# A change to a kernel

A Trainium2 kernel in raw Bass for eight cores. Each change is traced through the code before it is run; then its result is given, and at the end why.

## The inputs

From the reference program:

~~~python
kernel_name = 'mk_recurrent_d1_jaxref_2048_693f77'
~~~

The reference program's inputs, by name, type and shape, before any split over the cores:

~~~text
L0_attn_u: float32 [8, 2048, 2048]
L0_attn_W_in: float32 [10272, 2048]
L0_attn_W_out: float32 [2048, 4096]
L0_ffn_w1: float32 [8192, 2048]
L0_ffn_b1: float32 [8192]
L0_ffn_ln_g: float32 [8192]
L0_ffn_ln_b: float32 [8192]
L0_ffn_w2: float32 [2048, 8192]
L0_ffn_b2: float32 [2048]
~~~

## The kernel

This version passes the check below. Parts that the changes do not touch are left out, as marked.

~~~python
import numpy as np
from contextlib import ExitStack
import concourse.bass as bass
import concourse.mybir as mybir
from concourse.bass_utils import run_bass_kernel_spmd
F32 = mybir.dt.float32
BF16 = mybir.dt.bfloat16
F8 = mybir.dt.float8e4
AF = mybir.ActivationFunctionType
ALU = mybir.AluOpType
AX = mybir.AxisListType
MAGIC = 12582912.0
SC_ATT = 0.08838834764831845
NEG_HALF = -0.5
EPS = 1e-5
T, D, DI = 2048, 2048, 8192
NT, ND = 16, 16
# ... lines 18 to 20 left out
def build_nc():
    nc = bass.Bass("TRN2", target_bir_lowering=False)
    ctx = ExitStack()
    def inp(name, shape, dtype=F32):
        return nc.dram_tensor(name, shape, dtype, kind="ExternalInput").ap()
    def scr(name, shape, dtype):
        return nc.dram_tensor(name, shape, dtype, kind="Internal").ap()
    x_h = inp("x", [T, D])
    wv_h = inp("wv", [128, ND * 1024])
    wkq_h = inp("wkq", [10, 128, ND * 512])
    wout_h = inp("woutT", [4096, D])
    w1_h = inp("w1T", [D, DI])
    w2_h = inp("w2T", [DI, D])
    b1_h = inp("b1", [1, DI])
    g2_h = inp("lng", [1, DI])
    bb2_h = inp("lnb", [1, DI])
    b2_h = inp("b2", [1, D])
    cos_h = inp("cosT", [128, T])
    sin_h = inp("sinT", [128, T])
    tri_h = inp("trimask", [128, 1024])
    id_h = inp("ident", [128, 128])
    y_h = nc.dram_tensor("y", [T, D], F32, kind="ExternalOutput").ap()
    xq1_sc = scr("xq1_sc", [NT, 128, D], BF16)
    q_sc = scr("q_sc", [NKV, 128, NT, 4, 128], BF16)
    at_sc = scr("at_sc", [NT, 128, 4096], BF16)
    s_sc = scr("s_sc", [NT, 128, D], BF16)
    h_sc = scr("h_sc", [NT, 128, DI], F32)
    xq2_sc = scr("xq2_sc", [NT, 128, DI], BF16)
    w1t_sc = scr("w1t_sc", [8, 128, ND * 1024], F8)
# ... lines 50 to 57 stand in the diff
            sems[name] = ctx.enter_context(nc.semaphore(name))
        return sems[name]
    def sb(stack, name, shape, dtype, **kw):
        return stack.enter_context(nc.sbuf_tensor(name, shape, dtype, **kw))
    def pst(stack, name, shape, dtype):
        return stack.enter_context(nc.psum_tensor(name, shape, dtype))
    cpool = sb(ctx, "cpool", [128, 4], F32)
    nc.const_aps.register(F32, SC_ATT, cpool[:, 0:1])
    nc.const_aps.register(F32, NEG_HALF, cpool[:, 1:2])
# ... lines 67 to 72 stand in the diff
    c1c = sb(ctx, "c1c", [128, NT], F32)
    c2i = sb(ctx, "c2i", [128, 32], F32)
# ... lines 75 to 85 stand in the diff
    wv = sb(pa, "wv_sb", [128, ND * 1024], BF16)
    xld = [sb(pa, f"xld{j}", [128, D], F32) for j in range(3)]
# ... lines 88 to 94 stand in the diff
    pTq = [pst(pa, f"pTq{j}", [128, 1024], BF16) for j in range(2)]
    pV = [pst(pa, f"pV{j}", [128, 512], F32) for j in range(4)]
    pa.close()
    k_fm = sb(kv_ctx, "k_fm", [128, NKV * T], BF16, side="right")
    p2 = ExitStack()
# ... lines 100 to 106 stand in the diff
    pPr = [pst(p2, f"pPr{j}", [128, 1024], F32) for j in range(4)]
    p2.close()
    xn_ctx.close()
    p3 = ExitStack()
    qbuf = [sb(p3, f"qbuf{j}", [128, 4096], BF16) for j in range(2)]
    Pp = [sb(p3, f"Pp{j}", [128, 1024], BF16) for j in range(2)]
# ... lines 113 to 120 stand in the diff
    p3.close()
    kv_ctx.close()
    po = ExitStack()
    wob = [sb(po, f"wob{j}", [128, 32 * 512], BF16, side="right")
           for j in range(1)]
    pf = ExitStack()
    xq1b = sb(pf, "xq1b", [128, ND * T], BF16)
    w1b = [sb(pf, f"w1b{j}", [128, ND * 1024], F8) for j in range(2)]
    b1b = [sb(pf, f"b1b{j}", [128, 1024], F32) for j in range(2)]
# ... lines 130 to 137 stand in the diff
    pf.close()
    wob.append(sb(po, "wob1", [128, 32 * 512], BF16, side="right"))
    at = [sb(po, f"at{j}", [128, 4096], BF16) for j in range(3)]
    sst = [sb(po, f"sst{j}", [128, 512], BF16) for j in range(2)]
    gjunk = sb(po, "gjunk", [128, 2048], F8)
    gb2 = [sb(po, f"gb2{j}", [128, 4096], F32) for j in range(2)]
# ... lines 144 to 153 left out
    w2r = sb(pm, "w2r", [128, NOC * D], F8)
    x2q = [sb(pm, f"x2q{j}", [128, NOC * 128], BF16) for j in range(2)]
    b2bc = sb(pm, "b2bc", [128, D], F32)
    mz = [sb(pm, f"mz{j}", [128, D], F32) for j in range(2)]
    xcb = sb(pm, "xcb", [128, D], F32)
    scb = sb(pm, "scb", [128, D], BF16)
# ... lines 160 to 162 left out
        e.drain().then_inc(S("bar"), 1)
        e.wait_ge(S("bar"), 5 * k)
    def A_sync(s):
        def xload(i):
            if i >= 3:
                s.wait_ge(S("a_q"), i - 2)
# ... lines 169 to 195 stand in the diff
        def cols(i):
            b0 = 12 * (i % 2)
            return lambda k: stc[:, b0 + k:b0 + k + 1]
        def stats(i):
            c, bu = cols(i), xld[i % 3]
            v.wait_ge(S(f"a_x{i % 3}"), 16 * (i // 3 + 1))
# ... lines 202 to 208 left out
            v.tensor_scalar_add(c(VEPS), c(VAR), EPS).then_inc(S("a_var"), 1)
        def turned_q(i):
            xq_v = xqst[:].rearrange("p (dc t) -> p dc t", dc=ND)
# ... lines 212 to 221 left out
        for i in range(NT):
            c, bu = cols(i), xld[i % 3]
            v.wait_ge(S("a_inv"), i + 1)
            v.tensor_scalar(bu[:], bu[:], c(MU), c(INV), ALU.subtract,
                            ALU.mult)
# ... lines 227 to 230 left out
            v.tensor_scalar_add(c(M2E), c(M2E), EPS).then_inc(S("a_xn"), 1)
            v.reduce_max(c(MX), bu[:], AX.X, apply_absolute_value=True)
            v.wait_ge(S("a_rst"), i + 1)
            v.drain()
            m1 = m1c[:, i:i + 1]
            v.tensor_mul(m1, c(RST), c(MX))
            v.drain()
            v.tensor_scalar_max(m1, m1, EPS)
# ... lines 239 to 249 left out
            v.tensor_scalar(xqbf[:], bu[:], MAGIC, MAGIC, ALU.add,
                            ALU.subtract).then_inc(S("a_q"), 1)
        turned_q(NT - 1)
        barrier(v, 1)
    def A_act(s):
# ... lines 255 to 257 left out
        xn_v = xn_fm[:].rearrange("p (dc t) -> p dc t", dc=ND)
        def turned_x(i):
            for g in range(2):
                s.wait_ge(S("a_tn"), 2 * i + g + 1)
                s.copy(xn_v[:, g * 8:(g + 1) * 8, i * 128:(i + 1) * 128],
                       pTx[g][:].rearrange("p (j t) -> p j t", j=8)
                       ).then_inc(S("a_en"), 1)
        v_v = v_km[:].rearrange("p (kvh t) -> p kvh t", kvh=NKV)
        def v_out(i):
            for k in range(2):
                s.wait_ge(S("a_vmm"), 2 * i + k + 1)
                s.copy(v_v[:, 4 * k:4 * k + 4, i * 128:(i + 1) * 128],
# ... lines 270 to 281 stand in the diff
            s.activation(c(LNV), c(VEPS), AF.Ln)
            s.drain()
            s.activation(c(INV), c(LNV), AF.Exp,
                         scale=NEG_HALF).then_inc(S("a_inv"), 1)
            s.wait_ge(S("a_xn"), i + 1)
            s.activation(c(LNM), c(M2E), AF.Ln)
            s.drain()
            s.activation(c(RST), c(LNM), AF.Exp,
                         scale=NEG_HALF).then_inc(S("a_rst"), 1)
            if i >= 2:
                s.wait_ge(S("a_tn"), 2 * (i - 1))
            s.copy(xnbf[i % 2][:], bu[:]).then_inc(S("a_bf"), 1)
            s.wait_ge(S("a_qs"), i + 1)
# ... lines 295 to 304 stand in the diff
        for i in range(NT - 4, NT):
            v_out(i)
        barrier(s, 1)
    def A_pe(t):
        def turn_q(i):
            t.wait_ge(S("a_q"), i + 1)
            for g in range(2):
                if i >= 1:
                    t.wait_ge(S("a_eq"), 2 * (i - 1) + g + 1)
                for j in range(8):
                    dc = g * 8 + j
                    ins = t.transpose(pTq[g][:, j * 128:(j + 1) * 128],
                                      xqbf[:, dc * 128:(dc + 1) * 128],
                                      identb[:])
# ... lines 319 to 325 stand in the diff
                if u >= 4:
                    t.wait_ge(S("a_vev"), u - 3)
                for dc in range(ND):
                    ins = t.matmul(pV[u % 4][:],
                                   xn_fm[:, dc * T + i * 128:
                                         dc * T + (i + 1) * 128],
                                   wv[:, dc * 1024 + k * 512:
                                      dc * 1024 + (k + 1) * 512],
                                   start=(dc == 0), stop=(dc == ND - 1))
# ... lines 335 to 346 left out
                ins.then_inc(S("a_tn"), 1)
            if i >= 1:
                turn_q(i - 1)
            if i >= 3:
                proj_v(i - 3)
        turn_q(NT - 1)
# ... lines 353 to 359 stand in the diff
        g.wait_ge(S("a_st"), 16 * NT)
        barrier(g, 1)
# ... lines 362 to 389 stand in the diff
                for nb in range(2):
                    ins = t.matmul(
                        pPr[u % 4][:, nb * 512:(nb + 1) * 512],
                        wpr[b % 2][:, dc * 512 + h * 128:
                                   dc * 512 + (h + 1) * 128],
                        xn_fm[:, dc * T + tb * 1024 + nb * 512:
                              dc * T + tb * 1024 + (nb + 1) * 512],
                        start=(dc == 0), stop=(dc == ND - 1))
            ins.then_inc(S("p_mm"), 1)
        barrier(t, 2)
    def P_vec(v):
        v.wait_ge(S("rope_ld"), 32)
        for u in range(80):
            b, h, tb = u // 8, (u % 8) // 2, u % 2
            ps = pPr[u % 4]
            sl = slice(tb * 1024, (tb + 1) * 1024)
            if b < 2:
                kvh = b * 4 + h
                dst = k_fm[:, kvh * T + tb * 1024:kvh * T + (tb + 1) * 1024]
            else:
                dst = qstg[u % 2][:]
            v.wait_ge(S("p_mm"), u + 1)
            if u >= 18:
                v.wait_ge(S(f"p_st{u % 2}"), 16 * ((u - 16) // 2))
            v.drain()
            v.tensor_mul(a32[:], ps[:], cosT[:, sl])
            v.tensor_mul(b32[0:64, :], ps[64:128, :], ssT[0:64, sl])
            v.tensor_mul(b32[64:128, :], ps[0:64, :], ssT[64:128, sl])
            v.drain()
# ... lines 419 to 426 stand in the diff
                                                     qt=8)
                        ).then_inc(S(f"p_st{u % 2}"), 16)
# ... lines 429 to 574 stand in the diff
            s.dma_start(out=qbuf[qt % 2][:].rearrange("p (kvh f) -> p kvh f",
                                                      kvh=NKV),
# ... lines 577 to 588 stand in the diff
            qb = qbuf[qt % 2]
            if kt == 0 and kvp == 0:
                t.wait_ge(S(f"f_q{qt % 2}"), 16 * (qt // 2 + 1))
            if g >= 2:
                t.wait_ge(S("f_exp"), g - 1)
            for j in range(2):
                kvh = 2 * kvp + j
                ins = t.matmul(pS[g % 2][:, j * 512:(j + 1) * 512],
                               k_fm[:, kvh * T + kt * 128:
                                    kvh * T + (kt + 1) * 128],
                               qb[:, kvh * 512:(kvh + 1) * 512],
                               start=True, stop=True)
            ins.then_inc(S("f_s"), 1)
        def attend(a, kt):
            qt, kvp = blocks[a]
# ... lines 604 to 609 stand in the diff
                t.matmul(pAV[:, j * 512:(j + 1) * 512],
                         v_km[:, (kvh * 16 + kt) * 128:
                              (kvh * 16 + kt + 1) * 128],
                         Pp[g % 2][:, j * 512:(j + 1) * 512],
                         start=(kt == 0), stop=(kt == qt))
            for j in range(2):
                ins = t.matmul(pZ[:, j * 512:(j + 1) * 512], ones_bf[:],
                               Pp[g % 2][:, j * 512:(j + 1) * 512],
                               start=(kt == 0), stop=(kt == qt))
            ins.then_inc(S("f_av"), 1)
        for a, (qt, kvp) in enumerate(blocks):
            for kt in range(qt + 1):
                scores(a, kt)
                if kt >= 1:
                    attend(a, kt - 1)
# ... lines 625 to 630 stand in the diff
            v.tensor_tensor(pS[g % 2][:], pS[g % 2][:], tri2[:],
                            ALU.add).then_inc(S("f_mask"), 1)
            v.wait_ge(S("f_zr"), a + 1)
            if a >= 2:
# ... lines 635 to 643 stand in the diff
                g = step0[a] + kt
                if kt == qt:
                    s.wait_ge(S("f_mask"), a + 1)
                else:
                    s.wait_ge(S("f_s"), g + 1)
                if g >= 2:
                    s.wait_ge(S("f_av"), g - 1)
                s.activation(Pp[g % 2][:], pS[g % 2][:], AF.Exp,
                             scale=SC_ATT).then_inc(S("f_exp"), 1)
            s.wait_ge(S("f_av"), step0[a] + qt + 1)
            s.activation(zl[:], pZ[:], AF.Ln)
            s.drain()
            if a >= 1:
# ... lines 657 to 737 stand in the diff
            v.wait_ge(S(f"w2_st{c % 2}"), 16 * (c // 2))
        v.tensor_single_scalar(tb[:], buf[:], wsc[:, 4:5], ALU.is_lt,
                               saturate=False)
        v.drain()
        v.scalar_tensor_tensor(tb[:], buf[:], wsc[:, 3:4], tb[:], ALU.is_gt,
# ... lines 743 to 749 stand in the diff
        def w1_block(bp):
            if bp >= 2:
                s.wait_ge(S("h_mm"), (bp - 1) * NT)
                s.wait_ge(S("h_ev"), (bp - 1) * NT)
            s.dma_start(out=w1b[bp % 2][:], in_=w1t_sc[bp]
                        ).then_inc(S(f"h_w{bp % 2}"), 16)
            s.dma_start(out=b1b[bp % 2][:],
                        in_=b1_h[0, bp * 1024:(bp + 1) * 1024]
                        .partition_broadcast(128)
                        ).then_inc(S(f"h_b{bp % 2}"), 16)
# ... lines 760 to 762 left out
                        .rearrange("p (qt f) -> p qt f", qt=4),
                        in_=xq1_sc[4 * q:4 * q + 4].rearrange(
                            "qt d f -> d qt f")
                        ).then_inc(S(f"h_x{q}"), 16)
        w1_block(1)
        n = 0
# ... lines 769 to 779 stand in the diff
    def H_pe(t):
        for u in range(NUH):
            bp, qt = u // NT, u % NT
            if qt == 0:
                t.wait_ge(S(f"h_w{bp % 2}"), 16 * (bp // 2 + 1))
            if bp == 0 and qt % 4 == 0:
# ... lines 786 to 791 stand in the diff
                                   xq1b[:, qt * D + dc * 128:
                                        qt * D + (dc + 1) * 128],
                                   w1b[bp % 2][:, dc * 1024 + nb * 512:
                                               dc * 1024 + (nb + 1) * 512],
                                   start=(dc == 0), stop=(dc == ND - 1))
            ins.then_inc(S("h_mm"), 1)
        barrier(t, 4)
    def H_vec(v):
        def stats(b):
            v.wait_ge(S("h_gl"), 4 * (b + 1))
            for i in range(4):
                u = 4 * b + i
                bp, qt = u // NT, u % NT
                for nb in range(2):
                    k = (qt * 16 + bp * 2 + nb) * 6
# ... lines 807 to 810 left out
        for u in range(NUH):
            bp, qt = u // NT, u % NT
            b, i = u // 4, u % 4
            if qt == 0:
                v.wait_ge(S(f"h_b{bp % 2}"), 16 * (bp // 2 + 1))
            if i == 0 and b >= 2:
                v.wait_ge(S(f"h_st{b % 2}"), 16 * (b // 2))
                v.drain()
            v.wait_ge(S("h_mm"), u + 1)
            v.scalar_tensor_tensor(abuf[b % 2][:, i * 1024:(i + 1) * 1024],
                                   pF[u % 4][:], c1c[:, qt:qt + 1],
                                   b1b[bp % 2][:],
# ... lines 823 to 831 stand in the diff
        v.drain()
        for qt in range(NT):
            v.bn_aggr(agg[:, 2 * qt:2 * qt + 2],
                      hst[:, qt * 96:(qt + 1) * 96])
        v.drain()
        ag_v = agg[:].rearrange("p (qt k) -> p k qt", k=2)
        v.tensor_copy(mv[:, 0:16], ag_v[:, 0, :])
        v.tensor_scalar_add(mv[:, 16:32], ag_v[:, 1, :],
                            EPS).then_inc(S("h_var"), 1)
        while c < 64:
# ... lines 842 to 844 left out
    def H_act(s):
        c = 0
        for b in range(NBAT):
            ab = abuf[b % 2]
            for i in range(4):
                s.wait_ge(S("h_ev"), 4 * b + i + 1)
                s.activation(ab[:, i * 1024:(i + 1) * 1024],
                             ab[:, i * 1024:(i + 1) * 1024], AF.Silu)
            s.drain()
            for i in range(4):
# ... lines 855 to 864 stand in the diff
        s.activation(mv[:, 16:32], mv[:, 16:32], AF.Exp,
                     scale=NEG_HALF).then_inc(S("h_inv"), 1)
        barrier(s, 4)
    def H_pool(g):
        g.dma_start(out=wob[0][:].rearrange("p (h o) -> p h o", h=32),
                    in_=wout_h[:, 0:512].rearrange("(h p) o -> p h o", p=128)
                    ).then_inc(S("o_w0"), 16)
        def h_store(b):
            bp, qg = b // 4, b % 4
            g.wait_ge(S("h_gl"), 4 * (b + 1))
            g.dma_start(out=h_sc[4 * qg:4 * qg + 4, :,
                                 bp * 1024:(bp + 1) * 1024].rearrange(
                                     "q p o -> p q o"),
                        in_=abuf[b % 2][:].rearrange("p (q o) -> p q o", q=4)
# ... lines 879 to 891 stand in the diff
            c += 1
        for j in range(2):
            g.wait_ge(S(f"h_st{j}"), 16 * (NBAT // 2))
            g.wait_ge(S(f"w2_st{j}"), 16 * 32)
        g.wait_ge(S("h_inv"), 1)
        g.dma_start(out=mv_sc[:, :], in_=mv[:]).then_inc(S("h_mv"), 16)
        g.wait_ge(S("h_mv"), 16)
        barrier(g, 4)
    NS = 32
# ... lines 901 to 907 left out
    def O_load(s, u):
        s.dma_start(out=at[u % 3][:], in_=at_sc[u % NT]
                    ).then_inc(S(f"o_a{u % 3}"), 16)
    def G_sync(s):
# ... lines 912 to 919 left out
        for j, row in enumerate((g2_h, bb2_h)):
# ... lines 921 to 924 left out
        for k in range(1, NS):
            G_load(s, k)
        barrier(s, 5)
    def G_pe(t):
# ... lines 929 to 954 left out
        for k in range(NS - 3, NS):
# ... lines 956 to 958 left out
    def G_vec(v):
# ... lines 960 to 962 left out
        def affine(k):
            a, qt, th = ga[k % 3], k // 2, k % 2
            v.wait_ge(S(f"g_h{k % 3}"), 16 * (k // 3 + 1))
            v.scalar_tensor_tensor(a[:], a[:],
                                   mv2[:, th * 32 + qt:th * 32 + qt + 1],
                                   gb2[0][:], ALU.subtract, ALU.mult)
            v.drain()
            v.scalar_tensor_tensor(a[:], a[:],
                                   mv2[:, th * 32 + 16 + qt:
                                       th * 32 + 17 + qt],
                                   gb2[1][:], ALU.mult, ALU.add
                                   ).then_inc(S("g_y"), 1)
        def peak(k):
            v.drain()
            v.reduce_max(sc(k, 1), ga[k % 3][:], AX.X,
                         apply_absolute_value=True)
        def fold(k):
# ... lines 980 to 982 left out
            v.tensor_tensor(sc(k, 0), sc(k, 0), gs2[:, k % 2:k % 2 + 1],
                            ALU.add)
# ... lines 985 to 987 left out
            v.tensor_tensor(gst[:, b0 + 4:b0 + 5], sc(k, 0), sc(k, 2),
                            ALU.add)
            v.tensor_tensor(sc(k, 5), sc(k, 1), sc(k, 3), ALU.max)
            v.drain()
            v.tensor_scalar(sc(k, 4), sc(k, 4), 1.0 / DI, EPS, ALU.mult,
                            ALU.add).then_inc(S("g_ex"), 1)
        def scales(k):
            v.wait_ge(S("g_rst"), k + 1)
            v.tensor_scalar(sc(k, 5), sc(k, 5), sc(k, 6), EPS, ALU.mult,
# ... lines 997 to 999 left out
            v.tensor_scalar(c2i[:, cc:cc + 1], sc(k, 5), wsc[:, 5:6],
                            1.0 / 127.0, ALU.mult, ALU.mult)
            v.reciprocal(sc(k, 5), sc(k, 5))
            v.drain()
            v.tensor_scalar(sc(k, 7), sc(k, 6), sc(k, 5), 127.0, ALU.mult,
                            ALU.mult).then_inc(S("g_qs"), 1)
        def level(k):
# ... lines 1007 to 1009 left out
            v.tensor_single_scalar(gxq[k % 2][:], ga[k % 3][:], MAGIC,
                                   ALU.subtract).then_inc(S("g_xq"), 1)
# ... lines 1012 to 1015 left out
        for k in range(NS):
# ... lines 1017 to 1024 left out
        fold(NS - 1)
        level(NS - 2)
        scales(NS - 1)
        level(NS - 1)
        barrier(v, 5)
    def G_act(s):
# ... lines 1031 to 1033 left out
        def o_out(u):
# ... lines 1035 to 1037 left out
            s.copy(sst[u % 2][:], pO[u % 4][:]).then_inc(S("o_ev"), 1)
            if u + 3 < 64:
                O_load(s, u + 3)
        def turned(k):
# ... lines 1042 to 1044 left out
            for g in range(4):
                s.wait_ge(S("g_tr"), 4 * k + g + 1)
                s.copy(x2_v[:, :, :, 8 * g:8 * g + 8],
                       pT[g][:].rearrange("p (j t h) -> p t h j", j=8, h=2)
                       ).then_inc(S("g_te"), 1)
        def square(k):
# ... lines 1051 to 1054 left out
            s.activation(gjunk[:], ga[k % 3][:, 0:2048], AF.Square, saturate=False,
                         accum_out=sc(k, 0))
            s.drain()
            s.activation(gjunk[:], ga[k % 3][:, 2048:4096], AF.Square, saturate=False,
                         accum_out=gs2[:, k % 2:k % 2 + 1]
# ... lines 1060 to 1072 left out
        for k in range(NS):
# ... lines 1074 to 1086 left out
        rsq(NS - 1)
        shift(NS - 1)
        while u < 64:
            o_out(u)
            u += 1
        for k in range(NS - 3, NS):
            turned(k)
        barrier(s, 5)
    def G_pool(g):
# ... lines 1096 to 1107 left out
        def q_store(k):
            g.wait_ge(S("g_te"), 4 * (k + 1))
            g.dma_start(out=xq2_sc[k // 2, :, (k % 2) * 4096:
                                   (k % 2 + 1) * 4096],
                        in_=x2st[k % 2][:]).then_inc(S(f"g_st{k % 2}"), 16)
# ... lines 1113 to 1129 stand in the diff
        g.wait_ge(S("g_c2"), 16)
        for j in range(2):
            g.wait_ge(S(f"g_st{j}"), 16 * 16)
        for j in range(2):
            g.wait_ge(S(f"o_st{j}"), 16 * 32)
# ... lines 1135 to 1149 left out
        for qt in range(2, NT):
            acts(qt)
    def M_pe(t):
        for qt in range(NT):
# ... lines 1154 to 1157 left out
            for oc in range(NOC):
                if qt == 0 and oc % 4 == 0:
                    t.wait_ge(S(f"m_w{oc // 4}"), 16)
                for db in range(4):
                    ins = t.matmul(pM[2 * (qt % 2) + db // 2][
                                       :, (db % 2) * 512:(db % 2 + 1) * 512],
                                   x2_v[:, oc],
                                   w2r[:, oc * D + db * 512:
                                       oc * D + (db + 1) * 512],
# ... lines 1167 to 1169 left out
    def M_vec(v):
        v.wait_ge(S("m_c2"), 32)
        v.wait_ge(S("m_b2"), 16)
        for qt in range(NT):
# ... lines 1174 to 1176 left out
            for k in range(2):
                v.wait_ge(S("m_mm"), 2 * qt + k + 1)
                v.scalar_tensor_tensor(z[:, k * 1024:(k + 1) * 1024],
# ... lines 1180 to 1182 left out
                                       ALU.mult, ALU.add
# ... lines 1184 to 1191 left out
        for qt in range(NT):
# ... lines 1193 to 1203 left out
        for qt in range(NT):
# ... lines 1205 to 1260 left out
    ctx.close()
    return nc
def _rope_tables():
# ... lines 1264 to 1269 left out
    cos = np.cos(emb).astype(np.float32).T.copy()
    sin = np.sin(emb).astype(np.float32).T.copy()
    ss = sin.copy()
    ss[0:64] = -sin[0:64]
    return np.ascontiguousarray(cos), np.ascontiguousarray(ss)
def kernel(L0_attn_u, L0_attn_W_in, L0_attn_W_out, L0_ffn_w1, L0_ffn_b1,
# ... lines 1276 to 1278 left out
    wv = np.ascontiguousarray(
        w_in[4096:5120].reshape(1024, ND, 128).transpose(2, 1, 0)
        .reshape(128, ND * 1024))
    wkq = np.ascontiguousarray(
        w_in[5120:10240].reshape(10, 512, ND, 128).transpose(0, 3, 2, 1)
        .reshape(10, 128, ND * 512))
# ... lines 1285 to 1288 left out
    b1 = np.asarray(L0_ffn_b1, dtype=np.float32).reshape(1, DI)
    lng = np.asarray(L0_ffn_ln_g, dtype=np.float32).reshape(1, DI)
    lnb = np.asarray(L0_ffn_ln_b, dtype=np.float32).reshape(1, DI)
    b2 = np.asarray(L0_ffn_b2, dtype=np.float32).reshape(1, D)
# ... lines 1293 to 1299 left out
    for i in range(nb):
        in_maps.append(dict(
            x=np.ascontiguousarray(np.asarray(L0_attn_u[i],
                                              dtype=np.float32)),
            wv=wv, wkq=wkq, woutT=woutT, w1T=w1T, w2T=w2T, b1=b1, lng=lng,
# ... lines 1305 to 1310 left out
~~~

## The check

Each version is built for the chip and then run in the instruction-level simulator with its race detector on. The run must end, and the outputs must be finite and agree with the reference within bounds. A version can fail by a data race, a semaphore race, a deadlock, NaN or inf, wrong values, a read of memory that it has not written, or a refusal by the build. The simulator fills memory that was never written with NaN and refuses most reads of bytes that still belong to an earlier tile.

## Change 1, to the kernel above

~~~diff
--- before.py
+++ after.py
@@ -50,8 +50,6 @@
     w2t_sc = scr("w2t_sc", [128, NOC, D], F8)
     mv_sc = scr("mv_sc", [128, 32], F32)
     c2_sc = scr("c2_sc", [128, 32], F32)
-    wfold_sc = scr("wfold_sc", [2, 32], F32)
-    wrep_sc = scr("wrep_sc", [2, 128, 3], F32)
     sems = {}
     def S(name):
         if name not in sems:
@@ -67,6 +65,7 @@
     nc.const_aps.register(F32, -1.0, cpool[:, 2:3])
     nc.const_aps.register(F32, MAGIC, cpool[:, 3:4])
     ones_bf = sb(ctx, "ones_bf", [128, 128], BF16)
+    ones_f = sb(ctx, "ones_f", [128, 128], F32)
     identb = sb(ctx, "identb", [128, 128], BF16)
     identf = sb(ctx, "identf", [128, 128], F32)
     m1c = sb(ctx, "m1c", [128, NT], F32)
@@ -75,11 +74,11 @@
     c2c = sb(ctx, "c2c", [128, NT], F32)
     mv = sb(ctx, "mv", [128, 32], F32)
     wsc = sb(ctx, "wsc", [128, 8], F32)
-    srow = sb(ctx, "srow_w", [1, 96], F32)
     wacc = sb(ctx, "wacc", [128, 8], F32)
+    w1part = sb(ctx, "w1part", [128, 64], F32)
+    w2part = sb(ctx, "w2part", [128, 64], F32)
     kv_ctx = ExitStack()
     v_km = sb(kv_ctx, "v_km", [128, NKV * T], BF16, side="right")
-    tri2 = sb(kv_ctx, "tri2", [128, 1024], F32, side="right")
     xn_ctx = ExitStack()
     xn_fm = sb(xn_ctx, "xn_fm", [128, ND * T], BF16)
     pa = ExitStack()
@@ -88,7 +87,7 @@
     xnbf = [sb(pa, f"xnbf{j}", [128, D], BF16) for j in range(2)]
     xqbf = sb(pa, "xqbf", [128, D], BF16)
     xqst = sb(pa, "xqst", [128, D], BF16)
-    wstg = [sb(pa, f"wstg{j}", [128, 1024], F32) for j in range(2)]
+    w1a = [sb(pa, f"w1a{j}", [128, 2048], F32) for j in range(2)]
     bnst = sb(pa, "bnst", [128, 24], F32)
     stc = sb(pa, "stc", [128, 2 * 12], F32)
     pTx = [pst(pa, f"pTx{j}", [128, 1024], BF16) for j in range(2)]
@@ -100,7 +99,7 @@
     wpr = [sb(p2, f"wpr{j}", [128, ND * 512], BF16) for j in range(2)]
     cosT = sb(p2, "cosT_sb", [128, T], F32)
     ssT = sb(p2, "ssT_sb", [128, T], F32)
-    wst2 = [sb(p2, f"wst2{j}", [128, 1024], F32) for j in range(3)]
+    w1p = [sb(p2, f"w1p{j}", [128, 2048], F32) for j in range(2)]
     a32 = sb(p2, "a32", [128, 1024], F32)
     b32 = sb(p2, "b32", [128, 1024], F32)
     qstg = [sb(p2, f"qstg{j}", [128, 1024], BF16) for j in range(2)]
@@ -113,8 +112,10 @@
     zl = sb(p3, "zl", [128, 1024], F32)
     zr = sb(p3, "zr", [128, 1024], F32)
     atile = [sb(p3, f"atile{j}", [128, 1024], BF16) for j in range(2)]
-    wch1 = [sb(p3, f"wch1_{j}", [128, DI], F32) for j in range(2)]
-    tern1 = [sb(p3, f"tern1_{j}", [128, DI], F8) for j in range(2)]
+    tri2 = sb(p3, "tri2", [128, 1024], F32)
+    wch1 = [sb(p3, f"wch1_{j}", [128, 4096], F32) for j in range(2)]
+    tern1 = [sb(p3, f"tern1_{j}", [128, 4096], F8) for j in range(2)]
+    w1lt = [sb(p3, f"w1lt_{j}", [128, 4096], BF16) for j in range(2)]
     pS = [pst(p3, f"pS{j}", [128, 1024], F32) for j in range(2)]
     pAV = pst(p3, "pAV", [128, 1024], F32)
     pZ = pst(p3, "pZ", [128, 1024], F32)
@@ -130,8 +131,6 @@
     abuf = [sb(pf, f"abuf{j}", [128, 4096], F32) for j in range(2)]
     wch2 = [sb(pf, f"wch2_{j}", [128, D], F32) for j in range(2)]
     tern2 = [sb(pf, f"tern2_{j}", [128, D], F8) for j in range(2)]
-    wjunk = sb(pf, "wjunk", [128, D], BF16)
-    wpart = sb(pf, "wpart", [128, 64], F32)
     hst = sb(pf, "hst", [128, NT * 96], F32)
     agg = sb(pf, "agg", [128, 2 * NT], F32)
     pF = [pst(pf, f"pF{j}", [128, 1024], F32) for j in range(4)]
@@ -169,27 +168,20 @@
             s.dma_start(out=xld[i % 3][:],
                         in_=x_h[i * 128:(i + 1) * 128, :]
                         ).then_inc(S(f"a_x{i % 3}"), 16)
-        def wload(n):
-            if n >= 2:
-                s.wait_ge(S("a_cast"), n - 1)
-            s.dma_start(out=wstg[n % 2][:],
-                        in_=wv_h[:, n * 1024:(n + 1) * 1024]
-                        ).then_inc(S(f"a_w{n % 2}"), 16)
         xload(0)
         s.dma_start(out=identf[:], in_=id_h[:, :]).then_inc(S("ident_ld"), 16)
         xload(1)
-        wload(0)
-        wload(1)
         xload(2)
-        for n in range(2, ND):
-            wload(n)
-        s.dma_start(out=tri2[:], in_=tri_h[:, :]).then_inc(S("const_ld"), 16)
         for i in range(3, NT):
             xload(i)
-        s.wait_ge(S("const_ld"), 16)
+            for n in range(2 * (i - 3), 2 * (i - 2)):
+                if n >= 2:
+                    s.wait_ge(S("w1_sum"), n - 1)
+                w1_piece(s, w1a[n % 2], n)
         barrier(s, 1)
     def A_vec(v):
         v.memset(ones_bf[:], 1.0)
+        v.memset(ones_f[:], 1.0)
         v.memset(cpool[:, 0:1], SC_ATT)
         v.memset(cpool[:, 2:3], -1.0)
         v.memset(cpool[:, 1:2], NEG_HALF).then_inc(S("const_v"), 1)
@@ -270,12 +262,7 @@
                        pV[(2 * i + k) % 4][:].rearrange("p (j t) -> p j t",
                                                         j=4)
                        ).then_inc(S("a_vev"), 1)
-        def cast(n):
-            s.wait_ge(S(f"a_w{n % 2}"), 16 * (n // 2 + 1))
-            s.copy(wv[:, n * 1024:(n + 1) * 1024], wstg[n % 2][:]
-                   ).then_inc(S("a_cast"), 1)
         s.wait_ge(S("const_v"), 1)
-        n = 0
         for i in range(NT):
             c, bu = cols(i), xld[i % 3]
             s.wait_ge(S("a_var"), i + 1)
@@ -295,10 +282,9 @@
             s.mul(bu[:], bu[:], c(QS)).then_inc(S("a_tqs"), 1)
             if i >= 1:
                 turned_x(i - 1)
-            for k in range(6):
-                if n < ND:
-                    cast(n)
-                    n += 1
+            if i >= 3:
+                for n in range(2 * (i - 3), 2 * (i - 2)):
+                    w1_sum(s, w1a[n % 2], n)
             if i >= 4:
                 v_out(i - 4)
         turned_x(NT - 1)
@@ -319,7 +305,8 @@
                 ins.then_inc(S("a_tq"), 1)
         def proj_v(i):
             if i == 0:
-                t.wait_ge(S("a_cast"), ND)
+                for n in range(4):
+                    t.wait_ge(S(f"a_w{n}"), 16)
             t.wait_ge(S("a_en"), 2 * (i + 1))
             for k in range(2):
                 u = 2 * i + k
@@ -353,7 +340,21 @@
         for i in range(NT - 3, NT):
             proj_v(i)
         barrier(t, 1)
+    def w1_piece(s, buf, n):
+        c, k = n // 4, n % 4
+        src = (w1_h[c * 128:(c + 1) * 128, k * 2048:(k + 1) * 2048]
+               if n < 64 else w2_h[(n - 64) * 128:(n - 63) * 128, :])
+        s.dma_start(out=buf[:], in_=src).then_inc(S(f"w1_in{n % 2}"), 16)
+    def w1_sum(s, buf, n):
+        s.wait_ge(S(f"w1_in{n % 2}"), 16 * (n // 2 + 1))
+        s.activation(buf[:], buf[:], AF.Abs,
+                     accum_out=(w1part if n < 64 else w2part)[
+                         :, n % 64:n % 64 + 1]).then_inc(S("w1_sum"), 1)
     def A_pool(g):
+        for n in range(4):
+            g.dma_start(out=wv[:, n * 4096:(n + 1) * 4096],
+                        in_=wv_h[:, n * 4096:(n + 1) * 4096]
+                        ).then_inc(S(f"a_w{n}"), 16)
         for i in range(NT):
             g.wait_ge(S("a_eq"), 2 * (i + 1))
             g.dma_start(out=xq1_sc[i], in_=xqst[:]).then_inc(S("a_st"), 16)
@@ -362,28 +363,20 @@
     def P_sync(s):
         s.dma_start(out=cosT[:], in_=cos_h[:, :]).then_inc(S("rope_ld"), 16)
         s.dma_start(out=ssT[:], in_=sin_h[:, :]).then_inc(S("rope_ld"), 16)
-        for n in range(80):
-            b, k = n // 8, n % 8
-            if n >= 3:
-                s.wait_ge(S("p_cast"), n - 2)
-            s.dma_start(out=wst2[n % 3][:],
-                        in_=wkq_h[b, :, k * 1024:(k + 1) * 1024]
-                        ).then_inc(S(f"p_w{n % 3}"), 16)
+        for n in range(26, 128):
+            if n >= 28:
+                s.wait_ge(S("w1_sum"), n - 1)
+            w1_piece(s, w1p[n % 2], n)
         barrier(s, 2)
     def P_act(s):
-        for n in range(80):
-            b, k = n // 8, n % 8
-            s.wait_ge(S(f"p_w{n % 3}"), 16 * (n // 3 + 1))
-            if b >= 2:
-                s.wait_ge(S("p_mm"), 8 * (b - 1))
-            s.copy(wpr[b % 2][:, k * 1024:(k + 1) * 1024], wst2[n % 3][:]
-                   ).then_inc(S("p_cast"), 1)
+        for n in range(26, 128):
+            w1_sum(s, w1p[n % 2], n)
         barrier(s, 2)
     def P_pe(t):
         for u in range(80):
             b, h, tb = u // 8, (u % 8) // 2, u % 2
             if u % 8 == 0:
-                t.wait_ge(S("p_cast"), 8 * (b + 1))
+                t.wait_ge(S(f"p_w{b % 2}"), 16 * (b // 2 + 1))
             if u >= 4:
                 t.wait_ge(S("p_rope"), u - 3)
             for dc in range(ND):
@@ -419,8 +412,18 @@
             v.tensor_add(dst, a32[:], b32[:]).then_inc(S("p_rope"), 1)
         barrier(v, 2)
     def P_pool(g):
+        def wkq_block(b):
+            if b >= 2:
+                g.wait_ge(S("p_mm"), 8 * (b - 1))
+            g.dma_start(out=wpr[b % 2][:], in_=wkq_h[b]
+                        ).then_inc(S(f"p_w{b % 2}"), 16)
+        wkq_block(0)
+        wkq_block(1)
+        wkq_block(2)
         for u in range(16, 80):
             b, h, tb = u // 8, (u % 8) // 2, u % 2
+            if u % 8 == 0 and b + 1 < 10:
+                wkq_block(b + 1)
             g.wait_ge(S("p_rope"), u + 1)
             g.dma_start(out=q_sc[b - 2, :, tb * 8:(tb + 1) * 8, h, :],
                         in_=qstg[u % 2][:].rearrange("p (qt t) -> p qt t",
@@ -429,146 +432,31 @@
         for j in range(2):
             g.wait_ge(S(f"p_st{j}"), 16 * 32)
         barrier(g, 2)
-    WN = (16,)
-    WF = (DI,)
-    WELEM = (D * DI,)
-    W_H = (w1_h,)
-    WCH = (wch1,)
-    WTN = (tern1,)
-    def w_load(s, wi, n):
-        nch, F = WN[wi], WF[wi]
-        c = n % nch
-        if n >= 2:
-            s.wait_ge(S(f"w{wi}_used"), n - 1)
-        s.dma_start(out=WCH[wi][n % 2][:, 0:F],
-                    in_=W_H[wi][c * 128:(c + 1) * 128, :]
-                    ).then_inc(S(f"w{wi}_ld{n % 2}"), 16)
-    def w_stat(v, wi, c):
-        F = WF[wi]
-        if c == 0:
-            v.memset(wacc[:, wi:wi + 1], 0.0)
-        v.wait_ge(S(f"w{wi}_ld{c % 2}"), 16 * (c // 2 + 1))
+    def w_scale(v, wi, tot, elems):
+        v.tensor_scalar(wacc[:, 4:5], tot, 1.0 / elems, EPS, ALU.mult,
+                        ALU.max)
         v.drain()
-        v.tensor_reduce(wacc[:, 2 + wi:3 + wi], WCH[wi][c % 2][:, 0:F], AX.X,
-                        ALU.add, apply_absolute_value=True)
+        v.tensor_scalar_mul(wsc[:, 3 * wi:3 * wi + 1], wacc[:, 4:5], 0.5)
+        v.tensor_scalar_mul(wsc[:, 3 * wi + 1:3 * wi + 2], wacc[:, 4:5], -0.5)
+        v.tensor_scalar_mul(wsc[:, 3 * wi + 2:3 * wi + 3], wacc[:, 4:5], 1.0)
         v.drain()
-        v.tensor_add(wacc[:, wi:wi + 1], wacc[:, wi:wi + 1],
-                     wacc[:, 2 + wi:3 + wi]).then_inc(S(f"w{wi}_used"), 1)
-    def w_scales_vec(v, wi):
-        col, SB = 4 + 2 * wi, 48 * wi
-        r = srow[0:1, :]
-        v.drain()
-        v.tensor_copy(wacc[:, col:col + 1],
-                      wacc[:, wi:wi + 1]).then_inc(S(f"w{wi}_fold"), 1)
-        for k, h in enumerate((64, 32)):
-            v.wait_ge(S(f"w{wi}_half"), 16 * (k + 1))
-            v.drain()
-            v.tensor_tensor(wacc[0:h, col:col + 1], wacc[0:h, col:col + 1],
-                            wacc[0:h, col + 1:col + 2],
-                            ALU.add).then_inc(S(f"w{wi}_fold"), 1)
-        v.wait_ge(S(f"w{wi}_row"), 32)
-        v.drain()
-        v.reduce_sum(r[:, SB + 32:SB + 33], r[:, SB:SB + 32], AX.X)
-        v.drain()
-        v.tensor_scalar_mul(r[:, SB + 33:SB + 34], r[:, SB + 32:SB + 33],
-                            1.0 / WELEM[wi])
-        v.drain()
-        v.tensor_scalar_max(r[:, SB + 36:SB + 37], r[:, SB + 33:SB + 34], EPS)
-        v.drain()
-        v.tensor_scalar_mul(r[:, SB + 34:SB + 35], r[:, SB + 36:SB + 37], 0.5)
-        v.tensor_scalar_mul(r[:, SB + 35:SB + 36], r[:, SB + 36:SB + 37],
-                            -0.5)
-        v.drain().then_inc(S(f"w{wi}_fold"), 1)
-        v.wait_ge(S(f"w{wi}_rep"), 16 * 9)
-        if wi == 0:
-            v.tensor_scalar(c1c[:], m1c[:], wsc[:, 2:3], 1.0 / 127.0,
-                            ALU.mult, ALU.mult)
-    def w_scales_pool(g, wi):
-        col, SB = 4 + 2 * wi, 48 * wi
-        for k, h in enumerate((64, 32)):
-            g.wait_ge(S(f"w{wi}_fold"), k + 1)
-            g.dma_start(out=wacc[0:h, col + 1:col + 2],
-                        in_=wacc[h:2 * h, col:col + 1]
-                        ).then_inc(S(f"w{wi}_half"), 16)
-        g.wait_ge(S(f"w{wi}_fold"), 3)
-        g.dma_start(out=wfold_sc[wi, :], in_=wacc[0:32, col:col + 1]
-                    ).then_inc(S(f"w{wi}_row"), 16)
-        g.wait_ge(S(f"w{wi}_row"), 16)
-        g.dma_start(out=srow[0:1, SB:SB + 32], in_=wfold_sc[wi, :]
-                    ).then_inc(S(f"w{wi}_row"), 16)
-        g.wait_ge(S(f"w{wi}_fold"), 4)
-        g.dma_start(out=wrep_sc[wi, 0:1, :], in_=srow[0:1, SB + 34:SB + 37]
-                    ).then_inc(S(f"w{wi}_rep"), 16)
-        for k in range(7):
-            n = 1 << k
-            g.wait_ge(S(f"w{wi}_rep"), 16 * (k + 1))
-            g.dma_start(out=wrep_sc[wi, n:2 * n, :], in_=wrep_sc[wi, 0:n, :]
-                        ).then_inc(S(f"w{wi}_rep"), 16)
-        g.wait_ge(S(f"w{wi}_rep"), 16 * 8)
-        g.dma_start(out=wsc[:, 3 * wi:3 * wi + 3], in_=wrep_sc[wi, :, :]
-                    ).then_inc(S(f"w{wi}_rep"), 16)
-    def w_tern(v, wi, c):
-        nch, F = WN[wi], WF[wi]
-        n = nch + c
-        buf, tb = WCH[wi][n % 2], WTN[wi][c % 2]
-        v.wait_ge(S(f"w{wi}_ld{n % 2}"), 16 * (n // 2 + 1))
-        if c >= 2:
-            v.wait_ge(S(f"w{wi}_st{c % 2}"), 16 * (c // 2))
-        v.drain()
-        v.tensor_single_scalar(tb[:, 0:F], buf[:, 0:F],
-                               wsc[:, 3 * wi + 1:3 * wi + 2], ALU.is_lt,
-                               saturate=False)
-        v.drain()
-        v.scalar_tensor_tensor(tb[:, 0:F], buf[:, 0:F],
-                               wsc[:, 3 * wi:3 * wi + 1], tb[:, 0:F],
-                               ALU.is_gt, ALU.subtract,
-                               saturate=False).then_inc(S(f"w{wi}_used"), 1)
-    def w_store(g, wi, c):
-        nch, F = WN[wi], WF[wi]
-        tb = WTN[wi][c % 2]
-        g.wait_ge(S(f"w{wi}_used"), nch + c + 1)
-        g.dma_start(out=w1t_sc[:, :, c * 1024:(c + 1) * 1024].rearrange(
-                        "ob d o -> d ob o"),
-                    in_=tb[:, 0:F].rearrange("d (ob o) -> d ob o", ob=8)
-                    ).then_inc(S(f"w{wi}_st{c % 2}"), 16)
-    def w_steps(wi):
-        return 2 * WN[wi] + 1
-    def w_sync(s, wi, k):
-        nch = WN[wi]
-        if k == 0:
-            w_load(s, wi, 0)
-            w_load(s, wi, 1)
-        elif k < nch - 1:
-            w_load(s, wi, k + 1)
-        elif k == nch:
-            w_load(s, wi, nch)
-            w_load(s, wi, nch + 1)
-        elif nch < k < 2 * nch - 1:
-            w_load(s, wi, k + 1)
-    def w_vec(v, wi, k):
-        nch = WN[wi]
-        if k < nch:
-            w_stat(v, wi, k)
-        elif k == nch:
-            w_scales_vec(v, wi)
-        else:
-            w_tern(v, wi, k - nch - 1)
-    def w_pool(g, wi, k):
-        nch = WN[wi]
-        if k == nch:
-            w_scales_pool(g, wi)
-        elif k > nch:
-            w_store(g, wi, k - nch - 1)
-    def w_pool_end(g, wi):
-        for j in range(2):
-            g.wait_ge(S(f"w{wi}_st{j}"), 16 * (WN[wi] // 2))
     blocks = [(qt, kvp) for qt in range(NT) for kvp in range(4)]
     step0 = {}
     n_steps = 0
     for a, (qt, kvp) in enumerate(blocks):
         step0[a] = n_steps
         n_steps += qt + 1
+    def w1_load(s, n):
+        c, hf = n // 2, n % 2
+        if n >= 2:
+            s.wait_ge(S("w1_tern"), n - 1)
+        s.dma_start(out=wch1[n % 2][:],
+                    in_=w1_h[c * 128:(c + 1) * 128,
+                             hf * 4096:(hf + 1) * 4096]
+                    ).then_inc(S(f"w1_ld{n % 2}"), 16)
     def F_sync(s):
+        s.dma_start(out=tri2[:], in_=tri_h[:, :]).then_inc(S("const_ld"), 16)
+        w1n = 0
         for qt in range(NT):
             if qt >= 2:
                 s.wait_ge(S("f_s"), step0[4 * (qt - 2) + 3] + qt - 2 + 1)
@@ -577,12 +465,14 @@
                         in_=q_sc[:, :, qt, :, :].rearrange(
                             "kvh hd g t -> hd kvh (g t)")
                         ).then_inc(S(f"f_q{qt % 2}"), 16)
-            for kvp in range(4):
-                k = qt * 4 + kvp
-                if k < w_steps(0):
-                    w_sync(s, 0, k)
+            while w1n < min(32, max(2, 4 * qt - 14)):
+                w1_load(s, w1n)
+                w1n += 1
         barrier(s, 3)
     def F_pe(t):
+        t.wait_ge(S("w1_red"), 1)
+        t.matmul(pAV[:, 0:1], ones_f[:], wacc[:, 0:1], start=True, stop=True
+                 ).then_inc(S("w1_tot"), 1)
         def scores(a, kt):
             qt, kvp = blocks[a]
             g = step0[a] + kt
@@ -604,6 +494,8 @@
             g = step0[a] + kt
             if kt == 0 and a >= 1:
                 t.wait_ge(S("f_at"), a)
+            if kt == 0 and a == 0:
+                t.wait_ge(S("w1_sc"), 1)
             t.wait_ge(S("f_exp"), g + 1)
             for j in range(2):
                 kvh = 2 * kvp + j
@@ -625,6 +517,12 @@
             attend(a, qt)
         barrier(t, 3)
     def F_vec(v):
+        v.reduce_sum(wacc[:, 0:1], w1part[:], AX.X).then_inc(S("w1_red"), 1)
+        v.wait_ge(S("w1_tot"), 1)
+        w_scale(v, 0, pAV[:, 0:1], D * DI)
+        v.tensor_scalar(c1c[:], m1c[:], wsc[:, 2:3], 1.0 / 127.0,
+                        ALU.mult, ALU.mult).then_inc(S("w1_sc"), 1)
+        v.wait_ge(S("const_ld"), 16)
         for a, (qt, kvp) in enumerate(blocks):
             g = step0[a] + qt
             v.wait_ge(S("f_s"), g + 1)
@@ -635,9 +533,13 @@
                 v.wait_ge(S(f"f_st{a % 2}"), 16 * (a // 2))
             v.tensor_tensor(atile[a % 2][:], pAV[:], zr[:],
                             ALU.mult).then_inc(S("f_at"), 1)
-            if a < w_steps(0):
-                w_vec(v, 0, a)
+            if 16 <= a < 48:
+                w1_stt(v, a - 16)
         barrier(v, 3)
+    def at_store(s, a):
+        qt, kvp = blocks[a]
+        s.dma_start(out=at_sc[qt, :, kvp * 1024:(kvp + 1) * 1024],
+                    in_=atile[a % 2][:]).then_inc(S(f"f_st{a % 2}"), 16)
     def F_act(s):
         for a, (qt, kvp) in enumerate(blocks):
             for kt in range(qt + 1):
@@ -657,81 +559,56 @@
                 s.wait_ge(S("f_at"), a)
             s.activation(zr[:], zl[:], AF.Exp,
                          scale=-1.0).then_inc(S("f_zr"), 1)
+            if a >= 1:
+                at_store(s, a - 1)
+        s.wait_ge(S("f_at"), 64)
+        at_store(s, 63)
+        for j in range(2):
+            s.wait_ge(S(f"f_st{j}"), 16 * 32)
         barrier(s, 3)
+    def w1_stt(v, n):
+        tb = tern1[n % 2]
+        v.wait_ge(S("w1_lt"), n + 1)
+        if n >= 2:
+            v.wait_ge(S(f"w1_st{n % 2}"), 16 * (n // 2))
+        v.scalar_tensor_tensor(tb[:], wch1[n % 2][:], wsc[:, 0:1],
+                               w1lt[n % 2][:], ALU.is_gt, ALU.subtract,
+                               saturate=False).then_inc(S("w1_tern"), 1)
     def F_pool(g):
-        for a, (qt, kvp) in enumerate(blocks):
-            g.wait_ge(S("f_at"), a + 1)
-            g.dma_start(out=at_sc[qt, :, kvp * 1024:(kvp + 1) * 1024],
-                        in_=atile[a % 2][:]).then_inc(S(f"f_st{a % 2}"), 16)
-            if a < w_steps(0):
-                w_pool(g, 0, a)
+        def store(n):
+            c, hf = n // 2, n % 2
+            g.wait_ge(S("w1_tern"), n + 1)
+            g.dma_start(out=w1t_sc[4 * hf:4 * hf + 4, :,
+                                   c * 1024:(c + 1) * 1024].rearrange(
+                                       "ob d o -> d ob o"),
+                        in_=tern1[n % 2][:].rearrange("d (ob o) -> d ob o",
+                                                      ob=4)
+                        ).then_inc(S(f"w1_st{n % 2}"), 16)
+        g.wait_ge(S("w1_sc"), 1)
+        for n in range(32):
+            g.wait_ge(S(f"w1_ld{n % 2}"), 16 * (n // 2 + 1))
+            if n >= 2:
+                g.wait_ge(S("w1_tern"), n - 1)
+            g.tensor_single_scalar(w1lt[n % 2][:], wch1[n % 2][:],
+                                   wsc[:, 1:2], ALU.is_lt
+                                   ).then_inc(S("w1_lt"), 1)
+            if n >= 1:
+                store(n - 1)
+        store(31)
         for j in range(2):
-            g.wait_ge(S(f"f_st{j}"), 16 * 32)
-        w_pool_end(g, 0)
+            g.wait_ge(S(f"w1_st{j}"), 16 * 16)
         barrier(g, 3)
     NBP = 8
     NUH = NBP * NT
     NBAT = NUH // 4
-    TERN_U = 58
+    TERN_U = 4
     def w2_load(s, n):
-        c = n % 64
         if n >= 2:
             s.wait_ge(S("w2_used"), n - 1)
-        s.dma_start(out=wch2[n % 2][:], in_=w2_h[c * 128:(c + 1) * 128, :]
+        s.dma_start(out=wch2[n % 2][:], in_=w2_h[n * 128:(n + 1) * 128, :]
                     ).then_inc(S(f"w2_ld{n % 2}"), 16)
-    def w2_sum(s, c):
-        s.wait_ge(S(f"w2_ld{c % 2}"), 16 * (c // 2 + 1))
-        s.drain()
-        s.activation(wjunk[:], wch2[c % 2][:], AF.Abs,
-                     accum_out=wpart[:, c:c + 1]).then_inc(S("w2_used"), 1)
-    def w2_scale_step(v, k):
-        r = srow[0:1, :]
-        if k == 0:
-            v.wait_ge(S("w2_used"), 64)
-            v.reduce_sum(wacc[:, 6:7], wpart[:], AX.X).then_inc(S("w2_fold"), 1)
-        elif k <= 2:
-            h = 64 if k == 1 else 32
-            v.wait_ge(S("w2_half"), 16 * k)
-            v.drain()
-            v.tensor_tensor(wacc[0:h, 6:7], wacc[0:h, 6:7], wacc[0:h, 7:8],
-                            ALU.add).then_inc(S("w2_fold"), 1)
-        elif k == 3:
-            v.wait_ge(S("w2_row"), 32)
-            v.drain()
-            v.reduce_sum(r[:, 80:81], r[:, 48:80], AX.X)
-            v.drain()
-            v.tensor_scalar(r[:, 84:85], r[:, 80:81], 1.0 / (DI * D), EPS,
-                            ALU.mult, ALU.max)
-            v.drain()
-            v.tensor_scalar_mul(r[:, 82:83], r[:, 84:85], 0.5)
-            v.tensor_scalar_mul(r[:, 83:84], r[:, 84:85], -0.5)
-            v.drain().then_inc(S("w2_fold"), 1)
-        else:
-            v.wait_ge(S("w2_rep"), 16 * 9)
-    def w2_scale_pool(g):
-        for k, h in enumerate((64, 32)):
-            g.wait_ge(S("w2_fold"), k + 1)
-            g.dma_start(out=wacc[0:h, 7:8], in_=wacc[h:2 * h, 6:7]
-                        ).then_inc(S("w2_half"), 16)
-        g.wait_ge(S("w2_fold"), 3)
-        g.dma_start(out=wfold_sc[1, :], in_=wacc[0:32, 6:7]
-                    ).then_inc(S("w2_row"), 16)
-        g.wait_ge(S("w2_row"), 16)
-        g.dma_start(out=srow[0:1, 48:80], in_=wfold_sc[1, :]
-                    ).then_inc(S("w2_row"), 16)
-        g.wait_ge(S("w2_fold"), 4)
-        g.dma_start(out=wrep_sc[1, 0:1, :], in_=srow[0:1, 82:85]
-                    ).then_inc(S("w2_rep"), 16)
-        for k in range(7):
-            n = 1 << k
-            g.wait_ge(S("w2_rep"), 16 * (k + 1))
-            g.dma_start(out=wrep_sc[1, n:2 * n, :], in_=wrep_sc[1, 0:n, :]
-                        ).then_inc(S("w2_rep"), 16)
-        g.wait_ge(S("w2_rep"), 16 * 8)
-        g.dma_start(out=wsc[:, 3:6], in_=wrep_sc[1, :, :]
-                    ).then_inc(S("w2_rep"), 16)
     def w2_tern(v, c):
-        n = 64 + c
+        n = c
         buf, tb = wch2[n % 2], tern2[c % 2]
         v.wait_ge(S(f"w2_ld{n % 2}"), 16 * (n // 2 + 1))
         if c >= 2:
@@ -743,7 +620,7 @@
                                ALU.subtract,
                                saturate=False).then_inc(S("w2_used"), 1)
     def w2_store(g, c):
-        g.wait_ge(S("w2_used"), 64 + c + 1)
+        g.wait_ge(S("w2_used"), c + 1)
         g.dma_start(out=w2t_sc[:, c, :], in_=tern2[c % 2][:]
                     ).then_inc(S(f"w2_st{c % 2}"), 16)
     def H_sync(s):
@@ -769,11 +646,10 @@
         for bp in range(NBP):
             if bp >= 2:
                 w1_block(bp)
-            for k in range(16):
-                if n < 128:
-                    w2_load(s, n)
-                    n += 1
-        while n < 128:
+            for k in range(8 if bp >= 2 else 4):
+                w2_load(s, n)
+                n += 1
+        while n < 64:
             w2_load(s, n)
             n += 1
         barrier(s, 4)
@@ -786,6 +662,11 @@
                 t.wait_ge(S(f"h_x{qt // 4}"), 16)
             if u >= 4:
                 t.wait_ge(S("h_ev"), u - 3)
+            if u == TERN_U:
+                t.wait_ge(S("w2_red"), 1)
+                t.matmul(pF[u % 4][:, 0:1], ones_f[:], wacc[:, 6:7],
+                         start=True, stop=True).then_inc(S("w2_tot"), 1)
+                t.wait_ge(S("w2_sc"), 1)
             for dc in range(ND):
                 for nb in range(2):
                     ins = t.matmul(pF[u % 4][:, nb * 512:(nb + 1) * 512],
@@ -823,9 +704,14 @@
                                    ALU.mult, ALU.add).then_inc(S("h_ev"), 1)
             if i == 3 and b >= 1:
                 stats(b - 1)
-            if TERN_U - 5 <= u < TERN_U:
-                w2_scale_step(v, u - TERN_U + 5)
-            if u >= TERN_U and c < 64:
+            if u == TERN_U - 2:
+                v.reduce_sum(wacc[:, 6:7], w2part[:], AX.X
+                             ).then_inc(S("w2_red"), 1)
+            if u == TERN_U - 1:
+                v.wait_ge(S("w2_tot"), 1)
+                w_scale(v, 1, pF[TERN_U % 4][:, 0:1], D * DI)
+                v.drain().then_inc(S("w2_sc"), 1)
+            if u >= TERN_U and u % 2 == 0 and c < 64:
                 w2_tern(v, c)
                 c += 1
         stats(NBAT - 1)
@@ -855,10 +741,6 @@
                 s.activation(ab[:, i * 1024:(i + 1) * 1024],
                              ab[:, i * 1024:(i + 1) * 1024],
                              AF.Gelu).then_inc(S("h_gl"), 1)
-            for k in range(5):
-                if c < 64:
-                    w2_sum(s, c)
-                    c += 1
         s.wait_ge(S("h_var"), 1)
         s.activation(mv[:, 16:32], mv[:, 16:32], AF.Ln)
         s.drain()
@@ -879,13 +761,11 @@
                         ).then_inc(S(f"h_st{b % 2}"), 16)
         c = 0
         for u in range(NUH):
-            if u >= TERN_U and c < 64:
+            if u >= TERN_U and u % 2 == 0 and c < 64:
                 w2_store(g, c)
                 c += 1
             if u % 4 == 1 and u >= 5:
                 h_store(u // 4 - 1)
-            if u == TERN_U - 5:
-                w2_scale_pool(g)
         h_store(NBAT - 1)
         while c < 64:
             w2_store(g, c)
@@ -1113,17 +993,17 @@
         wout_block(1)
         u = 0
         for k in range(NS):
+            if k >= 3:
+                q_store(k - 3)
             while u < 64 and u < 2 * k + 1:
                 s_store(u)
                 u += 1
                 if u == 18 or u == 34:
                     wout_block(2 + (u - 18) // 16)
-            if k >= 4:
-                q_store(k - 4)
         while u < 64:
             s_store(u)
             u += 1
-        for k in range(NS - 4, NS):
+        for k in range(NS - 3, NS):
             q_store(k)
         g.wait_ge(S("g_qs"), NS)
         g.dma_start(out=c2_sc[:, :], in_=c2i[:]).then_inc(S("g_c2"), 16)
~~~

### Trace

1. Hunks in order.
- `wfold_sc` and `wrep_sc` go. `ones_f`, `w1part` and `w2part` are added, `srow` goes, and `tri2` moves from `kv_ctx` to `p3`.
- `w1a` replaces `wstg`, `w1p` replaces `wst2`; `wch1` and `tern1` are halved, `w1lt` is new; `wjunk` and `wpart` go.
- Phase A: `wv` arrives by Pool DMA (`a_w0..3`); 26 pieces of |w1| are summed (`w1_in`, `w1_sum`).
- Phase P: `wkq_block` on Pool (`p_w0/1`); pieces 26..127.
- Phase F: total through a matmul into `pAV`, a new ternary pipeline (`w1_ld`, `w1_lt`, `w1_tern`, `w1_st`), `at` stores on ACT.
- Phase H: total through `pF[0]`, `TERN_U = 4`, 64 `w2` loads. Phase G: `q_store` moved earlier.

2. Space in `pa`, bytes per partition. The `ctx` tensors: 16+256+512+256+512+64+64+128+64+128+32+32+256+256 = 2576. With `v_km` 32768, `xn_fm` 65536, `wv` 32768, `xld` 24576, `xnbf` 8192, `xqbf` and `xqst` 8192, `w1a` 16384, small 192: 191184. Fits.

3. Space in `p2`: 2576 + 65536 + `wpr` 32768 + cos/sin 16384 + `w1p` 16384 + `a32`, `b32`, `qstg` 12288 + `v_km`, `k_fm` 65536 = 211472. The Trainium skill gives about 208 KiB usable, so about 1,300 bytes remain. The old total was 640 less. It fits, narrowly. `p3` shrinks: 64+16 KiB becomes 32+8+16+4 KiB.

4. Phase A loads. Can sync and ACT block each other? At i=3 sync issues x 3, then pieces 0 and 1 without a wait; at i=4 pieces 2 and 3 wait `w1_sum` 1 and 2, both from ACT iteration 3, whose x is already loaded. At i=15 pieces 24, 25 wait 23, 24, from iteration 14. No cycle. `w1_in0` reaches 16*(n//2+1) one DMA at a time, since piece n+2 follows the sum of n.

5. `wv`: four 4096-column DMAs cast fp32 to bf16 on Pool, which is where the DMA rules of the Trainium skill put a cast. PE waits all four at `proj_v(0)`. Writer and reader are ordered. `const_ld` now increments only in F; its printed A wait is removed with it. Any wait in an omitted line cannot be judged.

6. Phase P sums. Piece 26 has no wait; piece 28 waits `w1_sum` 27, which is the sum of piece 26. Last: 127 waits 126, the sum of 125. Indices: n<64 gives 16 row blocks by 4 columns; n≥64 gives 64 row blocks of `w2_h`. Both part tensors are filled completely. `w1p` reuses freed memory only after barrier 1.

7. `wkq_block`: block 2 waits `p_mm` 8, blocks 0 and 1 do not wait. At u=16, block 3 waits `p_mm` 16. Could Pool waiting there starve stores that the vector engine needs? At u=24 block 4 waits `p_mm` 24; PE u=23 needs `p_rope` 20, so vector u=19, so store 17, which Pool already issued. At u=72, block 10 is excluded. PE waits 16*(b//2+1) on the matching parity. Overwriting `wpr` follows the last matmul of block b-2. Closed.

8. F total. `reduce_sum` → `w1_red` → PE fp32 matmul of `ones_f` (memset in A) into `pAV[:, 0:1]` → `w1_tot` → `w_scale`. The matmul sets start, so the old bits are cleared. Could PE overwrite `pAV`, or touch its bank, while the vector engine reads? `attend` for a=0, kt=0 waits `w1_sc`, raised after the drains; the intervening `scores` goes to `pS`. Vector reaches `w1_sc` without needing anything later. The columns 0.5, -0.5, 1.0 match the old order. `tri2` is read after `const_ld` 16.

9. Ternary loads in F. qt 0..4 allow 2 loads; qt=5 allows 6. Load 5 waits `w1_tern` 4, raised at a=19, the last block of qt 4, whose q was requested earlier. At a=18 vector needs load 2, which sync reaches after `f_s` of qt 3 and `w1_tern` 1. In general the last load of qt waits for a=4qt-1. For n=30, 31 (a=46, 47), loads come at qt=12, whose entry wait is the scores of qt 10; load 31 waits tern 30, a=45. No cycle.

10. Pool side: `lt(n)` waits load n and tern n-1, so `w1lt` slot n-2 has been consumed; then `store(n-1)`. Vector n=2 waits `w1_st0` 16, store 0, issued after `lt(1)`. Load n+2 waits tern n, which followed both readers of `wch1`. All operands are SBUF, so Pool meets no PSUM. (w > s) minus (w < -s) is the same formula, and bf16 holds 0 and 1. Destination `4*hf+ob` matches column hf*4096+ob*1024.

11. `at_store(a-1)` follows `f_at` ≥ a on ACT. Vector at a waits `f_st` of a-2, stored in ACT iteration a-1, before `f_zr` a+1. Slot 63 is stored after `f_at` 64. Closed.

12. H total. PE u=4 waits `h_ev` 1, so `pF[0]` is evacuated, then `w2_red` (vector u=2), matmul, `w2_sc`. Vector u=3 needs only `h_mm` 4, already issued, then `w2_tot`. No cycle; the matmuls of u=4 restart the group after the read and a drain.

13. H terns run at even u from 4: c=0..61, and 62, 63 go to the tails. Loads: bp 0 and 1 give 0..7; load 7 waits 6 terns (u=14), before `w1_block(2)`, needed at u=32. Load 15 waits c=13 at u=30; `w1_block(3)` waits `h_mm` 32; vector u=36 needs load 16, issued after that. Load 55 waits u=110. Pool: `h_store(0)` at u=5 follows `w2_store(0)`, so vector u=8 gets its `h_st0`. Orders agree.

14. G: `q_store(0)` now sits after `s_store(4)`, where it followed `s_store(8)`. Might ACT need later stores before `turned(0)`? If `sst` is released two outputs back, outputs through 6 can proceed. The ACT loop order is left out; its tail of NS-3 matches the new lag, and an earlier store frees `x2st` sooner. Nothing printed forms a cycle.

15. Forecast: no printed fault survives. The riskiest new access is the vector read of `pAV[:, 0:1]` against the first `attend`, closed by `t.wait_ge(S("w1_sc"), 1)`. Residual risk lies in the narrow `p2` space and the unseen G order. A pass is expected.

Verdict before the run: it passes the check (chance of passing: 82 in 100).

### Result

The version passed the check. It also gave the right result on a Trainium2 chip.

## Why change 1 passed

A near version deadlocked:

~~~text
DeadlockException: Deadlock detected!
simulate(): machine quiescent with 5 timeline(s) still parked — deadlock:
  Core 0: SP waits for DVE, DVE waits for PE, PE waits for SP.
  Core 0: SP is stuck at I-339 (EventSemaphore, just before kernel.py:452): w1_tern (Sem115) is 0 and must be >= 1. DVE I-21983 (TensorScalarPtr, kernel.py:569) would add 1, but comes 46 instructions after I-21937, where DVE is stuck; 31 more instructions would add to it.
[cut]
~~~

From that version to this one:

~~~diff
--- before.py
+++ after.py
@@ -116,4 +116,5 @@
     wch1 = [sb(p3, f"wch1_{j}", [128, 4096], F32) for j in range(2)]
     tern1 = [sb(p3, f"tern1_{j}", [128, 4096], F8) for j in range(2)]
+    w1lt = [sb(p3, f"w1lt_{j}", [128, 4096], BF16) for j in range(2)]
     pS = [pst(p3, f"pS{j}", [128, 1024], F32) for j in range(2)]
     pAV = pst(p3, "pAV", [128, 1024], F32)
@@ -456,4 +457,5 @@
     def F_sync(s):
         s.dma_start(out=tri2[:], in_=tri_h[:, :]).then_inc(S("const_ld"), 16)
+        w1n = 0
         for qt in range(NT):
             if qt >= 2:
@@ -464,6 +466,7 @@
                             "kvh hd g t -> hd kvh (g t)")
                         ).then_inc(S(f"f_q{qt % 2}"), 16)
-            for n in range(2 * qt, 2 * qt + 2):
-                w1_load(s, n)
+            while w1n < min(32, max(2, 4 * qt - 14)):
+                w1_load(s, w1n)
+                w1n += 1
         barrier(s, 3)
     def F_pe(t):
@@ -567,6 +570,8 @@
         tb = tern1[n % 2]
         v.wait_ge(S("w1_lt"), n + 1)
-        v.scalar_tensor_tensor(tb[:], wch1[n % 2][:], wsc[:, 0:1], tb[:],
-                               ALU.is_gt, ALU.subtract,
+        if n >= 2:
+            v.wait_ge(S(f"w1_st{n % 2}"), 16 * (n // 2))
+        v.scalar_tensor_tensor(tb[:], wch1[n % 2][:], wsc[:, 0:1],
+                               w1lt[n % 2][:], ALU.is_gt, ALU.subtract,
                                saturate=False).then_inc(S("w1_tern"), 1)
     def F_pool(g):
@@ -584,8 +589,8 @@
             g.wait_ge(S(f"w1_ld{n % 2}"), 16 * (n // 2 + 1))
             if n >= 2:
-                g.wait_ge(S(f"w1_st{n % 2}"), 16 * (n // 2))
-            g.tensor_single_scalar(tern1[n % 2][:], wch1[n % 2][:],
-                                   wsc[:, 1:2], ALU.is_lt,
-                                   saturate=False).then_inc(S("w1_lt"), 1)
+                g.wait_ge(S("w1_tern"), n - 1)
+            g.tensor_single_scalar(w1lt[n % 2][:], wch1[n % 2][:],
+                                   wsc[:, 1:2], ALU.is_lt
+                                   ).then_inc(S("w1_lt"), 1)
             if n >= 1:
                 store(n - 1)
~~~

The place most easily broken is F's queue on SP, which carries both the q loads and the w1 loads. `w1_load(s, n)` waits `w1_tern` n - 1 for n ≥ 2, and `w1_stt` raises that count only from a = 16, the first block of qt 4.

The near version issued loads 2*qt and 2*qt + 1, so at qt = 1 load 2 waited `w1_tern` ≥ 1. The q load of qt 2 stood behind it on SP. PE needs that q for its scores, and DVE needs those scores for `f_s` of a later block. DVE therefore never reached a = 16. This is the message: "`w1_tern` (Sem115) is 0 and must be >= 1", with the increment on DVE 46 instructions past where it is stuck. The message does not print DVE's own wait, but the 46 instructions fit the `f_s` wait of a = 8, the first block of qt 2: five instructions a block for a = 8 to 16, then the `w1_lt` wait.

The passing code caps the loads with `min(32, max(2, 4 * qt - 14))`: two through qt 4, then load 4*qt - 15 last for qt 5 to 11, and load 31 at qt 12. Load 4*qt - 15 waits for block 4*qt - 1, the last of qt - 1, whose q was issued earlier; load 31 waits for a = 45, in qt 11. The `w1lt` lines of the diff leave the wait in `w1_load` as it was. The deciding rule, from code and message, is that an in-order queue must not wait on work that needs a later entry of the same queue.

The trace in hindsight. The forecast was right. Step 9 decided it: it ran the load cap against the block that raises each count, found the wait of load 5 met at a = 19 and that of load 31 at a = 45, and so closed the fault of the near version. Step 14 rested on left-out lines of `G_act` and guessed how `sst` is released; step 5 left omitted waits open. The result settles the doubt of step 3, about 1,300 bytes left in `p2`, and that of step 14 about a cycle in G. The final step named the `pAV` read as riskiest; the near run shows the load order in F was the fragile place.

To carry over. When prefetch loads share an in-order issuing queue with the loads that feed the main loop, find the loop trip that raises each prefetch's wait, and check that every input of that trip is issued ahead of the wait on that queue.
